# A change to a kernel

A Trainium2 kernel in raw Bass. Each change is traced through the code before it is run; then its result is given, and at the end why.

## The inputs

The reference program's inputs, by name, type and shape:

~~~text
L0_attn_x: float32 [8, 512, 256]
L0_attn_Wqkv: float32 [256, 768]
L0_attn_Wo: float32 [256, 256]
L0_attn_bo: float32 [256]
L0_ffn_ln1_w: float32 [256]
L0_ffn_ln1_b: float32 [256]
L0_ffn_w_qkv: float32 [256, 768]
L0_ffn_w_proj: float32 [256, 256]
L0_ffn_ln2_w: float32 [256]
L0_ffn_ln2_b: float32 [256]
L0_ffn_gate_w: float32 [256, 8]
L0_ffn_gate_b: float32 [8]
L0_ffn_w1: float32 [8, 256, 1024]
L0_ffn_w2: float32 [8, 1024, 256]
~~~

## The kernel

This version passes the check below. Parts that the changes do not touch are left out, as marked.

~~~python
from contextlib import ExitStack
import numpy as np
import concourse.bass as bass
from concourse import mybir
FP32 = mybir.dt.float32
BF16 = mybir.dt.bfloat16
I32 = mybir.dt.int32
U32 = mybir.dt.uint32
ALU = mybir.AluOpType
ACT = mybir.ActivationFunctionType
AX = mybir.AxisListType
BATCH, T, D, H = 8, 512, 256, 16
HD = D // H
P = 128
TT = T // P
KD = D // P
HALF = HD // 2
E = 8
HEADS_AT_ONCE = 4
GROUPS = H // HEADS_AT_ONCE
QUADS = GROUPS * TT
CHUNKS = QUADS * HEADS_AT_ONCE
VW = 32
VS = HD + 1
Q_SLOTS = (0, 1, 2, 0, 1, 0)
K_SLOTS = (0, 0, 0, 1, 1, 2)
STACK = HD * len(Q_SLOTS)
ROW_STEP = 2 * len(Q_SLOTS)
NEG = 3
STACK_DMAS = 2 * len(Q_SLOTS)
F = 4 * D
KF = F // P
TILES = BATCH * T // P + E - 1
LOG_P = P.bit_length() - 1
EPS = 1e-5
SCALE = 1.0 / HD ** 0.5
ROOM = BATCH * T
ROW = 2 * D + 1
ROUTE_STEPS = 10
SPLIT_STEPS = 7
MAX_LEAD = 6
ROWS_AHEAD = 4
PROBS = 4
LAST_A = BATCH - 1
STAGES = 2 * BATCH + 2
PROJECTED = (
    dict(T0=(0, 0), T1=(0, 2), qA=(1, 3), qB=(2, 2), kA=(3, 3), kB=(4, 2), sq=(4, 2), nq=(5, 3),
         sk=(6, 0), uq=(6, 2), hq=(6, 3), nk=(7, 0), lq=(7, 1), uk=(8, 1), hk=(8, 2), lk=(9, 0),
         V0=(12, 0), V1=(14, 0)),
    dict(T0=(-2, 2), T1=(-1, 2), qA=(0, 2), qB=(1, 3), kA=(3, 1), mq=(3, 0), kB=(4, 3), mk=(6, 0),
         V0=(8, 2), V1=(12, 2), NG0=(14, 2)))
ATTENDED = (
    dict(TO0=(7, 3), TO1=(11, 3), TO2=(15, 3)),
    dict(NG1=(2, 1), NG2=(6, 1), TO0=(7, 3), NG3=(10, 1), TO1=(11, 3), TO2=(15, 3)))
FINISHED = (
    dict(TO3=(2, 3), TP0=(4, 0), TP1=(6, 3), WO0=(9, 3), WO1=(10, 2), R1=(11, 1), N10=(12, 0),
         N11=(12, 2), R2=(13, 1), N20=(14, 0), N21=(14, 2)),
    dict(TO3=(2, 3), TP0=(4, 0), TP1=(4, 3), WO0=(5, 3), WO1=(7, 0), R2=(8, 0), N20=(8, 2),
         N21=(9, 0), HT0=(10, 3), GT0=(11, 1), HT1=(12, 1), GT1=(12, 3), RT=(14, 0)))
PE_LAG = ({}, {})
ACT_LAG = (dict(other=1), dict(other=1))
DVE_LAG = (dict(other=0), dict(qA=3, qB=3, kA=3, kB=3, other=0))
POOL_LAG = (dict(other=0), dict(other=0))
SP_LAG = (dict(other=0), dict(mk=3, other=0))
PROJ_BANK = ("T0", "T1", "qA", "qB", "kA", "kB", "nq", "nk", "V0", "V1")
OUT_BANK = ("TO", "TP", "WO", "HT", "GT", "RT", "NG")
PARTS_OF = (("qA", "qB"), ("kA", "kB"))
def second(b):
    return b >= BATCH
def batches(n):
    there = lambda b: b if 0 <= b < 2 * BATCH else None
    return there(n), there(n - 1), there(n - 2)
def tasks(n, q, j, lag):
    now, found = CHUNKS * n + HEADS_AT_ONCE * q + j, []
    for stage in (n - 1, n, n + 1):
        projected, attended, finished = batches(stage)
        for b, places in ((finished, FINISHED), (attended, ATTENDED), (projected, PROJECTED)):
            if b is not None:
                late = lag[second(b)]
                found += [(name, b) for name, (quad, chunk) in places[second(b)].items()
                          if CHUNKS * stage + HEADS_AT_ONCE * quad + chunk
                          + late.get(name, late.get("other", 0)) == now]
    return found
class Ring:
    def __init__(self, name, banks, sem):
        self.banks, self.uses = banks, {}
# ... lines 87 to 89 left out
    def add(self, b, use, i):
        self.uses[b, use] = (len(self.uses) + 1, i, self.used[i])
        self.used[i] += 1
    def bank(self, b, use):
        return self.banks[self.uses[b, use][1]]
    def drain_sem(self, b, use):
        return self.drained[self.uses[b, use][1]]
    def free(self, b, use):
        _, i, before = self.uses[b, use]
        return self.drained[i], before
    def full(self, b, use):
        return self.filled, self.uses[b, use][0]
    def empty(self, b, use):
        _, i, before = self.uses[b, use]
        return self.drained[i], before + 1
def wait(eng, sem, value):
    if value > 0:
        eng.wait_ge(sem, value)
def program(nc, x, w_qkv1, w_o1, b_o, ln1_w, ln1_b, w_qkv2, w_o2, ln2_w, ln2_b, gate_w, gate_b,
            w1, w2, cos_t, sin_t, head_sum, ident, route_consts, out):
    ctx = ExitStack()
    with ctx:
        def sb(name, shape, dt=FP32):
            return ctx.enter_context(nc.sbuf_tensor(name, shape, dt))
        sems = {}
        def sem(name):
            if name not in sems:
                sems[name] = ctx.enter_context(nc.semaphore(name))
            return sems[name]
        def dram(name, shape, dt=FP32):
            return nc.dram_tensor(name, shape, dt).ap()
        x1_dram = dram("x1_dram", [BATCH, T, D])
        h1_dram = dram("h1_dram", [BATCH, T, D])
        rows_dram = dram("rows_dram", [E * ROOM + P, ROW])
        out_rows = dram("out_rows", [BATCH * T + P, D])
        psum = [ctx.enter_context(nc.psum_tensor(f"bank{i}", [P, T], FP32)) for i in range(8)]
        ident_sb = sb("ident_sb", [P, P])
        ident_bf = sb("ident_bf", [P, P], BF16)
        head_sum_sb = sb("head_sum_sb", [P, P])
        cos_sb = sb("cos_sb", [P, T])
        sin_sb = sb("sin_sb", [P, T])
        wqkv_sb = sb("wqkv_sb", [P, 2, KD, 3 * D])
# ... lines 132 to 134 left out
        gate_b_sb = sb("gate_b_sb", [P, E])
        eps_sb = sb("eps_sb", [P, 2])
        logits = sb("logits", [P, TT, E])
        def carve(space, pieces):
            at, got = 0, []
            for dims, shape, dt in pieces:
                n = int(np.prod(list(shape.values()))) * (1 if dt == FP32 else 2) // (
                    1 if dt == FP32 else 4)
                piece = space[:, at:at + n]
                if dt != FP32:
                    piece = piece.bitcast(dt)
                got.append(piece.rearrange(f"p ({dims}) -> p {dims}", **shape))
                at += n
            assert at <= space.shape[1], (at, space.shape)
            return got
        w1_space = sb("w1_space", [P, E * KD * F])
        w2_space = sb("w2_space", [P, E * KF * D])
        work_space = sb("work_space", [P, 7680])
        q_stack, k_stack = carve(w1_space, [("s h t", dict(s=2, h=H, t=T), BF16)] * 2)
        probs, v_aug, oT, onT = carve(w2_space, [
            ("s j t", dict(s=PROBS, j=HEADS_AT_ONCE, t=T), FP32),
            ("s n", dict(s=2, n=TT * H * VS + VW - VS), FP32),
            ("a t", dict(a=1, t=T), FP32),
            ("u t k c", dict(u=2, t=2, k=KD, c=P), FP32)])
        oT = oT[:, 0, :]
        trig, rest = carve(w2_space[:, (E - 2) * KF * D:], [
            ("n t", dict(n=4, t=T), FP32), ("a c t", dict(a=2, c=2, t=T), FP32)])
        x_sb, res_sb, xT, sq, rs, parts = carve(work_space, [
            ("t d", dict(t=TT, d=D), FP32), ("t d", dict(t=TT, d=D), FP32),
            ("k t", dict(k=KD, t=T), FP32), ("c t", dict(c=2, t=T), FP32),
            ("a t", dict(a=1, t=T), FP32),
            ("a n c t", dict(a=2, n=3, c=2, t=T), BF16)])
        rs = rs[:, 0, :]
        (w1_sb,) = carve(w1_space, [("e k f", dict(e=E, k=KD, f=F), FP32)])
        (w2_sb,) = carve(w2_space, [("e k d", dict(e=E, k=KF, d=D), FP32)])
        w1_odd, z_sb = carve(wqkv_sb[:, :, :, :].rearrange("p a k n -> p (a k n)"), [
            ("k f", dict(k=KD, f=F), FP32), ("s d", dict(s=2, d=D), FP32)])
# ... lines 172 to 180 left out
        rank_c, room_c, tile_c, tok_c, pad_c = (
            route_c[:, lo:hi] for lo, hi in zip(at[:-1].tolist(), at[1:].tolist()))
# ... lines 183 to 202 left out
        row_sb = sb("row_sb", [P, TT, ROW])
# ... lines 204 to 210 left out
        pad_set = sem("pad_set")
        tiles_ready = sem("tiles_ready")
        padded = sem("padded")
# ... lines 214 to 229 left out
        on = sb("on", [P, TT, D])
# ... lines 231 to 235 left out
        pool_cell = sb("pool_cell", [P, 2])
        negm = sb("negm", [P, TT, HEADS_AT_ONCE])
        neg_rest = sb("neg_rest", [P, TT, HEADS_AT_ONCE])
        neg_parts = sb("neg_parts", [P, TT, NEG, HEADS_AT_ONCE], BF16)
        neg_T = sb("neg_T", [NEG * HEADS_AT_ONCE, T], BF16)
        consts_in = sem("consts_in")
        later_in = sem("later_in")
        consts_set = sem("consts_set")
        pool_set = sem("pool_set")
        neg_step = sem("neg_step")
        neg_ready = sem("neg_ready")
        neg_in = sem("neg_in")
        x_in = sem("x_in")
        res_in = sem("res_in")
        res_ready = sem("res_ready")
        sq_done = sem("sq_done")
        rot_done = sem("rot_done")
        rs_ready = sem("rs_ready")
        high_done = sem("high_done")
        mid_done = sem("mid_done")
        p_step = sem("p_step")
        parts_ready = sem("parts_ready")
        stack_in = [sem("q_in"), sem("k_in")]
# ... lines 259 to 270 left out
        h_ready = sem("h_ready")
        x_out = [sem("x_out0"), sem("x_out1")]
        h_out = [sem("h_out0"), sem("h_out1")]
        N_FIRST, N_LATER, N_CONST_OPS = 7, 12, 4
        st_banks, mx_banks, pv_bank = psum[0:4], (psum[3], psum[7]), psum[6]
        p_ring = Ring("proj", [psum[4]], sem)
        o_ring = Ring("out", [psum[5], psum[7]], sem)
        mx_ring = Ring("max", mx_banks, sem)
        for n in range(-1, STAGES + 1):
            for q in range(QUADS):
                for j in range(HEADS_AT_ONCE):
                    for name, b in tasks(n, q, j, PE_LAG):
                        if name in PROJ_BANK:
                            p_ring.add(b, name, 0)
                        elif name[:2] in OUT_BANK:
                            o_ring.add(b, name, len(o_ring.uses) % 2 if n <= LAST_A else 0)
        for b in range(BATCH, 2 * BATCH):
# ... lines 288 to 290 left out
        def st_bank(b, c):
            if b < LAST_A:
                return st_banks[c % 4], CHUNKS * b + c - 3
            return st_banks[(CHUNKS * (b - LAST_A) + c) % 3], CHUNKS * b + c - 2
        def tiles(ap, b):
            return ap[b].rearrange("(t p) d -> p t d", p=P)
        def pair_of(ap, b, u):
            return ap[b, 2 * u * P:2 * (u + 1) * P, :].rearrange("(t p) d -> p t d", p=P)
        def max_tiles(n, q):
            projected, attended, _ = batches(n)
            b, at = (projected, q - QUADS + MAX_LEAD)
            if at < 0:
                b, at = attended, at + QUADS
            if b is None or not second(b):
                return []
            return [(b, at // TT, HEADS_AT_ONCE * (at % TT) + j) for j in range(HEADS_AT_ONCE)]
        def split_group(n, q):
            projected, attended, _ = batches(n)
            b, at = (projected, q - QUADS + MAX_LEAD)
            if at <= 0:
                b, at = attended, at + QUADS
            if b is None or not second(b) or at % TT:
                return []
            return [(b, at // TT - 1)]
# ... lines 315 to 324 left out
        def r_count(b, which):
            return 2 * b + which if not second(b) else 2 * BATCH + (b - BATCH) + 1
        block = ctx.enter_context(nc.Block())
        @block.tensor
        def _(pe):
            pe.wait_ge(consts_in, 16 * N_FIRST)
            pe.wait_ge(consts_set, N_CONST_OPS)
            def score(b, c):
                q, j = c // HEADS_AT_ONCE, c % HEADS_AT_ONCE
                g, kt = q // TT, q % TT
                rows = STACK + (NEG if second(b) else 0)
                if c == 0:
                    for arrived in stack_in:
                        pe.wait_ge(arrived, 16 * STACK_DMAS * (b + 1))
                if second(b) and j == 0 and kt == 0:
                    pe.wait_ge(neg_in, 16 * GROUPS * (b - BATCH) + 16 * (g + 1))
                bank, read = st_bank(b, c)
                wait(pe, exps, read)
                nc.tensor.matmul(bank[:, :],
                                 k_stack[0:rows, b % 2, HEADS_AT_ONCE * g + j,
                                         kt * P:(kt + 1) * P],
                                 q_stack[0:rows, b % 2, HEADS_AT_ONCE * g + j, :],
                                 start=True, stop=True).then_inc(scores, 1)
# ... lines 348 to 374 left out
            def task(name, b):
# ... lines 376 to 382 left out
                bank = ring.bank(b, name)
                wait(pe, *ring.free(b, name))
                if name in ("T0", "T1"):
                    pe.wait_ge(x_in, 16 * b + 16)
                    for t in range(TT):
                        last = nc.tensor.transpose(bank[:, t * P:(t + 1) * P],
                                                   x_sb[:, t, u * P:(u + 1) * P], ident_sb[:, :])
                elif name in ("qA", "qB", "kA", "kB"):
                    if name == "qA":
                        pe.wait_ge(*ring.empty(b, "T0"))
                        pe.wait_ge(*ring.empty(b, "T1"))
                    c = ("qA", "qB", "kA", "kB").index(name)
                    for k in range(KD):
                        last = nc.tensor.matmul(bank[:, :],
                                                wqkv_sb[:, second(b), k, c * P:(c + 1) * P],
                                                xT[:, k, :], start=(k == 0), stop=(k == KD - 1))
                elif name in ("nq", "nk"):
                    pe.wait_ge(sq_done, 2 * b + (1 if name == "nq" else 2))
                    for k in range(2):
                        last = nc.tensor.matmul(bank[:, :], head_sum_sb[:, :], sq[:, k, :],
                                                start=(k == 0), stop=(k == 1))
                elif name in ("V0", "V1"):
                    for j in range(2):
                        tt = 2 * u + j
                        for k in range(KD):
                            last = nc.tensor.matmul(bank[:, j * D:(j + 1) * D],
                                                    xT[:, k, tt * P:(tt + 1) * P],
                                                    wqkv_sb[:, second(b), k, 2 * D:3 * D],
                                                    start=(k == 0), stop=(k == KD - 1))
                elif kind == "TO":
# ... lines 413 to 462 left out
            for n in range(-1, STAGES + 1):
                projected, attended, finished = batches(n)
                if n == 1:
                    pe.wait_ge(later_in, 16 * N_LATER)
                    pe.wait_ge(pool_set, 2)
                for q in range(QUADS):
                    largest = max_tiles(n, q)
                    for j in range(HEADS_AT_ONCE):
# ... lines 471 to 502 left out
            def expert_of(j):
                return pe.value_load(tile_expert[0:1, j:j + 1], min_val=0, max_val=E - 1)
            def down(j, e):
                pe.wait_ge(gelu_done, 2 * j + 2)
                wait(pe, sum_done, j - 1)
                for k in range(KF):
                    last = nc.tensor.matmul(
                        psum[5 + j % 2][:, 0:D], hidT[:, j % 2, k, :],
                        w2_sb[:, bass.ds(e, 1), k, :].rearrange("p a d -> p (a d)"),
                        start=(k == 0), stop=(k == KF - 1))
                last.then_inc(down_done, 1)
# ... lines 514 to 522 left out
            down(TILES - 1, expert_of(TILES - 1))
        @block.scalar
        def _(act):
            nc.scalar.preload_act_table_set("natural_log_exp_and_others")
            def exp(b, c):
                q, j = c // HEADS_AT_ONCE, c % HEADS_AT_ONCE
                act.wait_ge(scores, CHUNKS * b + (c + 1))
                if j == 0:
                    wait(act, pv_done, QUADS * b + q + 1 - PROBS)
                nc.scalar.activation(probs[:, q % PROBS, j, :], st_bank(b, c)[0][:, :],
                                     ACT.Exp, scale=SCALE).then_inc(exps, 1)
# ... lines 534 to 616 left out
                    act.dma_start(dst[:, e, :, :], src[e].rearrange("(k p) f -> p k f", p=P)
                                  ).then_inc(weights_in[which], 16)
            def load_x(b):
                if b:
                    act.wait_ge(*p_ring.full(b - 1, "T1"))
                if second(b):
                    for stored in h_out:
                        act.wait_ge(stored, 16 * (b - BATCH + 1))
                act.dma_start(x_sb[:, :, :], tiles(h1_dram if second(b) else x, b % BATCH)
                              ).then_inc(x_in, 16)
            def load_residual(b):
                if b:
                    act.wait_ge(*o_ring.empty(b - 1, "WO1"))
                if second(b):
                    for stored in x_out:
                        act.wait_ge(stored, 16 * (b - BATCH + 1))
                    wait(act, sum_ready, 2 * (b - BATCH))
                act.dma_start(res_sb[:, :, :], tiles(x1_dram if second(b) else x, b % BATCH)
                              ).then_inc(res_in, 16)
            load_x(0)
            act.wait_ge(consts_set, N_CONST_OPS)
            last = 2 * BATCH - 1
            for n in range(-1, STAGES + 1):
                projected, attended, finished = batches(n)
# ... lines 641 to 683 left out
        @block.vector
        def _(dve):
            ve = nc.vector
            dve.wait_ge(consts_in, 16 * N_FIRST)
            ve.tensor_copy(ident_bf[:, :], ident_sb[:, :]).then_inc(consts_set, 1)
            ve.tensor_copy(row_sb[:, 0, 2 * D:ROW].bitcast(U32), pad_c
                           ).then_inc(pad_set, 1)
            ve.memset(eps_sb[:, 0:1], EPS).then_inc(consts_set, 1)
            ve.memset(eps_sb[:, 1:2], 1e-6).then_inc(consts_set, 1)
            ve.memset(ones_sb[:, :], 1.0)
            ve.memset(one_hot[:, TT, :], 0.0)
            ve.memset(ones_bf[:, :], 1.0).then_inc(consts_set, 1)
            stepped = [0]
            def stepping(op):
                op.then_inc(dve_step, 1)
                stepped[0] += 1
            def all_steps():
                dve.wait_ge(dve_step, stepped[0])
# ... lines 702 to 749 left out
            def routing_step(b, k, op):
                op.then_inc(route_step, 1)
                dve.wait_ge(route_step, ROUTE_STEPS * b + k)
            def over(ap, n):
                return ap.unsqueeze(1).to_broadcast([P, n, E])
# ... lines 755 to 766 left out
            def rows_of_tokens(b, own):
                ring = o_ring
                sums = ring.bank(b, "RT")
                dve.wait_ge(*ring.full(b, "RT"))
                wait(dve, rows_free, own)
                ve.tensor_copy(row_sb[:, :, 2 * D].bitcast(U32), token[:, :]
                               ).then_inc(route_step, 1)
                routing_step(own, 6, ve.tensor_tensor(
                    slot3[:, :, :], sums[:, 0:TT * E].rearrange("p (t e) -> p t e", t=TT),
                    over(next_row[:, 0:E], TT), ALU.add))
                ve.tensor_tensor(next_row[:, 0:E], next_row[:, 0:E], sums[:, TT * E:(TT + 1) * E],
                                 ALU.add).then_inc(ring.drain_sem(b, "RT"), 1)
                ve.tensor_scalar(token[:, :], token[:, :], float(T), None, ALU.add
                                 ).then_inc(route_step, 1)
                routing_step(own, 8, ve.tensor_tensor(slot3[:, :, :], slot3[:, :, :],
                                                    one_hot[:, 0:TT, :], ALU.mult))
                routing_step(own, 9, ve.tensor_reduce(slot_f[:, :], slot3[:, :, :], axis=AX.X,
                                                    op=ALU.add))
                routing_step(own, 10, ve.tensor_copy(slot_u[:, :], slot_f[:, :]))
                dve.wait_ge(*ring.empty(b, "RT"))
                ve.memset(wait_cell[:, :], 0.0).then_inc(slots_ready, 1)
# ... lines 788 to 794 left out
            def normalise(dst, which, t):
                return ve.tensor_scalar(dst, xo[:, t, :], mv[:, which, t, 0:1],
                                        rstd[:, which, t:t + 1], ALU.subtract, ALU.mult)
            def task(name, b):
                kind, u = name[:2], int(name[-1]) if name[-1].isdigit() else 0
                p, o = p_ring, o_ring
                if name in ("T0", "T1") and not second(b):
                    dve.wait_ge(*p.full(b, name))
                    ve.tensor_copy(xT[:, u, :], p.bank(b, name)[:, :]
                                   ).then_inc(p.drain_sem(b, name), 1)
                elif name in ("qA", "qB", "kA", "kB"):
                    qk, half = "qk".index(name[0]), "AB".index(name[1])
                    bank = p.bank(b, name)
                    if not second(b):
                        dve.wait_ge(*p.full(b, name))
                        wait(dve, rot_done, 2 * b + qk)
                        first, then = (sin_sb, cos_sb) if half else (cos_sb, sin_sb)
                        ve.tensor_tensor(trig[:, 2 * half, :], bank[:, :], first[:, :], ALU.mult)
                        ve.tensor_tensor(trig[:, 2 * half + 1, :], bank[:, :], then[:, :],
                                         ALU.mult).then_inc(p.drain_sem(b, name), 1)
                    else:
                        dve.wait_ge(high_done, 4 * (b - BATCH) + (2 * qk + half + 1))
# ... lines 817 to 884 left out
                    rows_of_tokens(b, b - BATCH)
            for n in range(-1, STAGES + 1):
                if n == 1:
                    dve.wait_ge(later_in, 16 * N_LATER)
                    ve.tensor_copy(earlier_bf[:, :], route_c[:, 0:P])
                    ve.tensor_copy(next_row[:, :], room_c)
                    ve.tensor_copy(token[:, :], tok_c)
                    dve.wait_ge(padded, 16 * (E + 1))
                for q in range(QUADS):
                    for b, g in split_group(n, q):
                        neg_split(b, g)
# ... lines 896 to 984 left out
        def _(pool):
            pool.memset(row_sb[:, 0, 0:2 * D], 0.0).then_inc(pad_set, 1)
            pool.memset(v_aug[:, :, :], 1.0).then_inc(pool_set, 1)
            pool.wait_ge(pool_set, 1)
            pool.memset(k_stack[STACK:STACK + NEG, :, :, :], 1.0).then_inc(pool_set, 1)
            pool.wait_ge(pool_set, 2)
            pool.memset(pool_cell[:, :], 0.0).then_inc(pool_set, 1)
            pool.wait_ge(pool_set, 3)
            pool.wait_ge(consts_in, 16 * N_FIRST)
            def task(name, b):
                kind, u = name[:2], int(name[-1]) if name[-1].isdigit() else 0
                if name in ("qB", "kB") and not second(b):
                    qk = "qk".index(name[0])
                    for half in PARTS_OF[qk]:
                        pool.wait_ge(*p_ring.empty(b, half))
                    wait(pool, parts_ready, 2 * b + (qk - 1))
                    pool.tensor_tensor(rest[:, qk, 0, :], trig[:, 0, :], trig[:, 2, :],
                                       ALU.subtract)
                    pool.tensor_tensor(rest[:, qk, 1, :], trig[:, 1, :], trig[:, 3, :], ALU.add
                                       ).then_inc(rot_done, 1)
                elif name in ("lq", "lk", "mq", "mk"):
                    qk = "qk".index(name[1])
                    pool.wait_ge(mid_done, 2 * b + (qk + 1))
                    pool.tensor_tensor(parts[:, qk, 2, :, :], rest[:, qk, :, :],
                                       parts[:, qk, 1, :, :], ALU.subtract
                                       ).then_inc(parts_ready, 1)
                elif name == "TO3" and not second(b):
                    pool.wait_ge(res_in, 16 * b + 16)
                    pool.tensor_tensor(res_sb[:, :, :], res_sb[:, :, :],
                                       rows_sb[:, 0:1, :].to_broadcast([P, TT, D]), ALU.add
                                       ).then_inc(res_ready, 1)
                elif kind == "WO" and second(b):
                    pool.wait_ge(*o_ring.empty(b, name))
                    pool.tensor_tensor(row_sb[:, 2 * u:2 * u + 2, D:2 * D],
                                       res_sb[:, 2 * u:2 * u + 2, :], xo[:, 2 * u:2 * u + 2, :],
                                       ALU.add).then_inc(sum_ready, 1)
                elif name == "RT":
                    pool.wait_ge(h_ready, 2 * b + 2)
                    pool.wait_ge(sum_ready, 2 * (b - BATCH) + 2)
                    pool.wait_ge(slots_ready, b - BATCH + 1)
                    pool.tensor_tensor(pool_cell[:, 0:1], pool_cell[:, 0:1], pool_cell[:, 0:1],
                                       ALU.add)
                    for t in range(TT):
                        pool.indirect_dma_start(
                            rows_dram, bass.IndirectOffsetOnAxis(slot_u[:, t:t + 1], 0),
                            row_sb[:, t, :], None).then_inc(dispatched, 16)
                    pool.wait_ge(dispatched, 16 * TT * (b - BATCH) + 16 * TT)
                    pool.tensor_tensor(pool_cell[:, 1:2], pool_cell[:, 1:2], pool_cell[:, 1:2],
                                       ALU.add).then_inc(rows_free, 1)
                elif kind == "N2":
                    r = 3 if second(b) else 1
                    both = hn[:, 2 * u:2 * u + 2, :]
                    pool.wait_ge(hn_ready, TT * b + 2 * u + 2)
                    pool.tensor_tensor(both, both, rows_sb[:, r:r + 1, :].to_broadcast([P, 2, D]),
                                       ALU.mult).then_inc(hw_step, 1)
                    pool.wait_ge(hw_step, 2 * b + u + 1)
                    pool.tensor_tensor(both, both,
                                       rows_sb[:, r + 1:r + 2, :].to_broadcast([P, 2, D]),
                                       ALU.add).then_inc(h_ready, 1)
            for n in range(-1, STAGES + 1):
                if n == 1:
                    pool.wait_ge(later_in, 16 * N_LATER)
                    pool.wait_ge(padded, 16 * (E + 1))
                for q in range(QUADS):
                    for j in range(HEADS_AT_ONCE):
                        for name, b in tasks(n, q, j, POOL_LAG):
# ... lines 1051 to 1059 left out
                    o_sb[:, s, :], None).then_inc(out_stored[s], 16)
        @block.sync
        def _(sp):
            first = (
                (ident_sb[:, :], ident),
                (wqkv_sb[:, 0, 0, :], w_qkv1[0:P, :]), (wqkv_sb[:, 0, 1, :], w_qkv1[P:D, :]),
                (cos_sb[:, :], cos_t), (sin_sb[:, :], sin_t), (head_sum_sb[:, :], head_sum),
                (route_c[:, :], route_consts))
            later = (
                (wo_sb[:, 0, :, :], w_o1.rearrange("(k p) n -> p k n", p=P)),
# ... lines 1070 to 1074 left out
                (wqkv_sb[:, 1, 0, :], w_qkv2[0:P, :]), (wqkv_sb[:, 1, 1, :], w_qkv2[P:D, :]),
                (wo_sb[:, 1, :, :], w_o2.rearrange("(k p) n -> p k n", p=P)),
                (gate_w_sb[:, 0, :], gate_w[0:P, :]), (gate_w_sb[:, 1, :], gate_w[P:D, :]),
                (gate_b_sb[:, :], gate_b.partition_broadcast(P)))
            assert (len(first), len(later)) == (N_FIRST, N_LATER)
            for dst, src in first:
                sp.dma_start(dst, src).then_inc(consts_in, 16)
            for dst, src in later:
                sp.dma_start(dst, src).then_inc(later_in, 16)
            sp.wait_ge(pad_set, 2)
            for e in range(E + 1):
                sp.dma_start(rows_dram[e * ROOM:e * ROOM + P, :], row_sb[:, 0, :]
                             ).then_inc(padded, 16)
            def task(name, b):
                kind, u = name[:2], int(name[-1]) if name[-1].isdigit() else 0
                if name in ("lq", "lk", "mq", "mk"):
                    qk = "qk".index(name[1])
                    stack, slots = ((q_stack, Q_SLOTS), (k_stack, K_SLOTS))[qk]
                    sp.wait_ge(parts_ready, 2 * b + (qk + 1))
                    wait(sp, scores, CHUNKS * (b - 1))
                    for slot, part in enumerate(slots):
                        for half in range(2):
                            sp.dma_start(stack[2 * slot + half:STACK:ROW_STEP, b % 2, :, :],
                                         parts[:, qk, part, half, :]
                                         ).then_inc(stack_in[qk], 16)
                elif kind == "N1":
                    sp.wait_ge(x1_ready, TT * b + 2 * u + 2)
                    sp.dma_start(pair_of(x1_dram, b, u), xo[:, 2 * u:2 * u + 2, :]
                                 ).then_inc(x_out[u], 16)
                elif kind == "N2" and not second(b):
                    sp.wait_ge(h_ready, 2 * b + u + 1)
                    sp.dma_start(pair_of(h1_dram, b, u), hn[:, 2 * u:2 * u + 2, :]
                                 ).then_inc(h_out[u], 16)
                elif kind == "NG":
                    sp.wait_ge(*o_ring.empty(b, name))
                    sp.dma_start(q_stack[STACK:STACK + NEG, b % 2,
                                         HEADS_AT_ONCE * u:HEADS_AT_ONCE * (u + 1), :],
                                 neg_T[:, :]).then_inc(neg_in, 16)
            for n in range(-1, STAGES + 1):
                for q in range(QUADS):
                    for j in range(HEADS_AT_ONCE):
                        for name, b in tasks(n, q, j, SP_LAG):
                            task(name, b)
# ... lines 1118 to 1132 left out
def lay_out(**inputs):
    a = {k.removeprefix("L0_"): np.asarray(v) for k, v in inputs.items()}
    def columns(w):
        qk = w[:, :2 * D].reshape(D, 2, H, 2, HALF).transpose(0, 1, 3, 4, 2).reshape(D, 2 * D)
        return np.ascontiguousarray(np.concatenate([qk, w[:, 2 * D:]], axis=1))
    inv_freq = (1.0 / np.float32(10000.0) ** (np.arange(HALF, dtype=np.float32) / np.float32(HALF)))
    angles = (np.arange(T, dtype=np.float32)[None, :] * inv_freq.astype(np.float32)[:, None])
    table = lambda f: np.repeat(f(angles).astype(np.float32), H, axis=0)
    of_head = np.arange(P) % H
    return {
        "x": a["attn_x"], "w_qkv1": columns(a["attn_Wqkv"]), "w_o1": a["attn_Wo"],
        "b_o": a["attn_bo"], "ln1_w": a["ffn_ln1_w"], "ln1_b": a["ffn_ln1_b"],
        "w_qkv2": columns(a["ffn_w_qkv"]), "w_o2": a["ffn_w_proj"], "ln2_w": a["ffn_ln2_w"],
        "ln2_b": a["ffn_ln2_b"], "gate_w": a["ffn_gate_w"], "gate_b": a["ffn_gate_b"],
# ... lines 1147 to 1149 left out
        "route_consts": np.concatenate([
            np.triu(np.ones((P, P)), 1), np.tile(E - np.arange(E), (P, 1)),
            np.tile(ROOM * np.arange(E + 1), (P, 1)), np.tile(np.arange(TILES), (P, 1)),
            np.arange(P)[:, None] + P * np.arange(TT)[None, :],
            BATCH * T + np.arange(P)[:, None]], axis=1).astype(np.float32),
    }
def kernel(**inputs):
    import concourse.bacc as bacc
    from concourse.bass_utils import run_bass_kernel_spmd
    nc = bacc.Bacc("TRN2", target_bir_lowering=False, num_devices=1)
    arrays, args = {}, {}
    for name, a in lay_out(**inputs).items():
        a = np.ascontiguousarray(a)
        arrays[f"in_{name}_dram"] = a
        args[name] = nc.dram_tensor(f"in_{name}_dram", a.shape, mybir.dt.from_np(a.dtype),
                                    kind="ExternalInput").ap()
    args["out"] = nc.dram_tensor("out_0_dram", (BATCH, T, D), FP32, kind="ExternalOutput").ap()
    program(nc, **args)
    return run_bass_kernel_spmd(nc, [arrays], core_ids=[0]).results[0]["out_0_dram"]
~~~

## The check

Each version is built for the chip and then run in the instruction-level simulator with its race detector on. The run must end, and the outputs must be finite and agree with the reference within bounds. A version can fail by a data race, a semaphore race, a deadlock, NaN or inf, wrong values, a read of memory that it has not written, or a refusal by the build. The simulator fills memory that was never written with NaN and refuses most reads of bytes that still belong to an earlier tile. The race detector takes semaphore waits and drains, with what follows from them, as order. Queue order serves between TensorE's matmuls and transposes, except in the row-tile case below; on another engine it does not order a compute instruction's write after an earlier compute instruction's read, whatever the distance. It also counts as data races, when nothing orders them, two engines on one PSUM bank and 32-partition quadrant, reads included; two matmuls from different row tiles of one tiling mode into one bank and quadrant; and two Pool instructions in which different Q7 cores both read or both write the same 16 partitions, the cores being counted from each operand's start partition. A wait on an engine's compute instruction covers its earlier compute instructions. Most reads of SBUF or PSUM bytes last written under another tensor's name are refused, padding included.

## Change 1, to the kernel above

~~~diff
--- before.py
+++ after.py
@@ -44,8 +44,8 @@
 LAST_A = BATCH - 1
 STAGES = 2 * BATCH + 2
 PROJECTED = (
-    dict(T0=(0, 0), T1=(0, 2), qA=(1, 3), qB=(2, 2), kA=(3, 3), kB=(4, 2), sq=(4, 2), nq=(5, 3),
-         sk=(6, 0), uq=(6, 2), hq=(6, 3), nk=(7, 0), lq=(7, 1), uk=(8, 1), hk=(8, 2), lk=(9, 0),
+    dict(qA=(0, 3), qB=(1, 2), kA=(2, 3), kB=(3, 3), sq=(3, 3), aq=(4, 3), nq=(5, 3), sk=(6, 0),
+         uq=(6, 3), hq=(7, 0), ak=(7, 1), nk=(8, 0), lq=(7, 2), uk=(9, 0), hk=(9, 1), lk=(9, 3),
          V0=(12, 0), V1=(14, 0)),
     dict(T0=(-2, 2), T1=(-1, 2), qA=(0, 2), qB=(1, 3), kA=(3, 1), mq=(3, 0), kB=(4, 3), mk=(6, 0),
          V0=(8, 2), V1=(12, 2), NG0=(14, 2)))
@@ -105,8 +105,8 @@
 def wait(eng, sem, value):
     if value > 0:
         eng.wait_ge(sem, value)
-def program(nc, x, w_qkv1, w_o1, b_o, ln1_w, ln1_b, w_qkv2, w_o2, ln2_w, ln2_b, gate_w, gate_b,
-            w1, w2, cos_t, sin_t, head_sum, ident, route_consts, out):
+def program(nc, x, x_t, w_qkv1, w_o1, b_o, ln1_w, ln1_b, w_qkv2, w_o2, ln2_w, ln2_b, gate_w, gate_b,
+            w1, w2, cos_t, sin_t, head_sum, ident, route_consts, ones_pairs, out):
     ctx = ExitStack()
     with ctx:
         def sb(name, shape, dt=FP32):
@@ -159,12 +159,14 @@
         oT = oT[:, 0, :]
         trig, rest = carve(w2_space[:, (E - 2) * KF * D:], [
             ("n t", dict(n=4, t=T), FP32), ("a c t", dict(a=2, c=2, t=T), FP32)])
-        x_sb, res_sb, xT, sq, rs, parts = carve(work_space, [
-            ("t d", dict(t=TT, d=D), FP32), ("t d", dict(t=TT, d=D), FP32),
+        x_space, res_sb, xT, sq, rs, parts = carve(work_space, [
+            ("a n", dict(a=1, n=TT * D), FP32), ("t d", dict(t=TT, d=D), FP32),
             ("k t", dict(k=KD, t=T), FP32), ("c t", dict(c=2, t=T), FP32),
             ("a t", dict(a=1, t=T), FP32),
             ("a n c t", dict(a=2, n=3, c=2, t=T), BF16)])
         rs = rs[:, 0, :]
+        x_sb = x_space[:, 0, :].rearrange("p (t d) -> p t d", t=TT)
+        xT_of_x = x_space[:, 0, :].rearrange("p (k t) -> p k t", k=KD)
         (w1_sb,) = carve(w1_space, [("e k f", dict(e=E, k=KD, f=F), FP32)])
         (w2_sb,) = carve(w2_space, [("e k d", dict(e=E, k=KF, d=D), FP32)])
         w1_odd, z_sb = carve(wqkv_sb[:, :, :, :].rearrange("p a k n -> p (a k n)"), [
@@ -238,17 +240,21 @@
         neg_rest = sb("neg_rest", [P, TT, HEADS_AT_ONCE])
         neg_parts = sb("neg_parts", [P, TT, NEG, HEADS_AT_ONCE], BF16)
         neg_T = sb("neg_T", [NEG * HEADS_AT_ONCE, T], BF16)
+        w_in = sem("w_in")
+        trig_in = sem("trig_in")
         consts_in = sem("consts_in")
+        ident_ready = sem("ident_ready")
         later_in = sem("later_in")
         consts_set = sem("consts_set")
         pool_set = sem("pool_set")
         neg_step = sem("neg_step")
         neg_ready = sem("neg_ready")
         neg_in = sem("neg_in")
-        x_in = sem("x_in")
+        x_in = [sem("x_in0"), sem("x_in1")]
         res_in = sem("res_in")
         res_ready = sem("res_ready")
         sq_done = sem("sq_done")
+        sq_added = sem("sq_added")
         rot_done = sem("rot_done")
         rs_ready = sem("rs_ready")
         high_done = sem("high_done")
@@ -271,9 +277,9 @@
         h_ready = sem("h_ready")
         x_out = [sem("x_out0"), sem("x_out1")]
         h_out = [sem("h_out0"), sem("h_out1")]
-        N_FIRST, N_LATER, N_CONST_OPS = 7, 12, 4
+        N_FIRST, N_LATER, N_CONST_OPS = 5, 13, 3
         st_banks, mx_banks, pv_bank = psum[0:4], (psum[3], psum[7]), psum[6]
-        p_ring = Ring("proj", [psum[4]], sem)
+        p_ring = Ring("proj", [psum[i] for i in (4, 0, 1, 2, 3, 5, 6, 7)], sem)
         o_ring = Ring("out", [psum[5], psum[7]], sem)
         mx_ring = Ring("max", mx_banks, sem)
         for n in range(-1, STAGES + 1):
@@ -281,7 +287,7 @@
                 for j in range(HEADS_AT_ONCE):
                     for name, b in tasks(n, q, j, PE_LAG):
                         if name in PROJ_BANK:
-                            p_ring.add(b, name, 0)
+                            p_ring.add(b, name, 0 if b else len(p_ring.uses))
                         elif name[:2] in OUT_BANK:
                             o_ring.add(b, name, len(o_ring.uses) % 2 if n <= LAST_A else 0)
         for b in range(BATCH, 2 * BATCH):
@@ -292,6 +298,10 @@
             if b < LAST_A:
                 return st_banks[c % 4], CHUNKS * b + c - 3
             return st_banks[(CHUNKS * (b - LAST_A) + c) % 3], CHUNKS * b + c - 2
+        def x_transposed(b):
+            return xT if second(b) or b % 2 else xT_of_x
+        def trig_of(b, qk):
+            return probs[:, 0, :, :] if b == 0 and qk else trig
         def tiles(ap, b):
             return ap[b].rearrange("(t p) d -> p t d", p=P)
         def pair_of(ap, b, u):
@@ -327,8 +337,7 @@
         block = ctx.enter_context(nc.Block())
         @block.tensor
         def _(pe):
-            pe.wait_ge(consts_in, 16 * N_FIRST)
-            pe.wait_ge(consts_set, N_CONST_OPS)
+            pe.wait_ge(w_in, 16 * KD)
             def score(b, c):
                 q, j = c // HEADS_AT_ONCE, c % HEADS_AT_ONCE
                 g, kt = q // TT, q % TT
@@ -383,30 +392,34 @@
                 bank = ring.bank(b, name)
                 wait(pe, *ring.free(b, name))
                 if name in ("T0", "T1"):
-                    pe.wait_ge(x_in, 16 * b + 16)
+                    pe.wait_ge(x_in[b % 2], 16 * (b // 2) + 16)
                     for t in range(TT):
                         last = nc.tensor.transpose(bank[:, t * P:(t + 1) * P],
                                                    x_sb[:, t, u * P:(u + 1) * P], ident_sb[:, :])
                 elif name in ("qA", "qB", "kA", "kB"):
-                    if name == "qA":
+                    if name == "qA" and second(b):
                         pe.wait_ge(*ring.empty(b, "T0"))
                         pe.wait_ge(*ring.empty(b, "T1"))
+                    elif name == "qA":
+                        pe.wait_ge(x_in[b % 2], 16 * (b // 2) + 16)
                     c = ("qA", "qB", "kA", "kB").index(name)
                     for k in range(KD):
                         last = nc.tensor.matmul(bank[:, :],
                                                 wqkv_sb[:, second(b), k, c * P:(c + 1) * P],
-                                                xT[:, k, :], start=(k == 0), stop=(k == KD - 1))
+                                                x_transposed(b)[:, k, :],
+                                                start=(k == 0), stop=(k == KD - 1))
                 elif name in ("nq", "nk"):
-                    pe.wait_ge(sq_done, 2 * b + (1 if name == "nq" else 2))
-                    for k in range(2):
-                        last = nc.tensor.matmul(bank[:, :], head_sum_sb[:, :], sq[:, k, :],
-                                                start=(k == 0), stop=(k == 1))
+                    if b == 0 and name == "nq":
+                        pe.wait_ge(consts_in, 16 * N_FIRST)
+                    pe.wait_ge(sq_added, 2 * b + (1 if name == "nq" else 2))
+                    last = nc.tensor.matmul(bank[:, :], head_sum_sb[:, :], sq[:, 0, :],
+                                            start=True, stop=True)
                 elif name in ("V0", "V1"):
                     for j in range(2):
                         tt = 2 * u + j
                         for k in range(KD):
                             last = nc.tensor.matmul(bank[:, j * D:(j + 1) * D],
-                                                    xT[:, k, tt * P:(tt + 1) * P],
+                                                    x_transposed(b)[:, k, tt * P:(tt + 1) * P],
                                                     wqkv_sb[:, second(b), k, 2 * D:3 * D],
                                                     start=(k == 0), stop=(k == KD - 1))
                 elif kind == "TO":
@@ -464,7 +477,9 @@
                 projected, attended, finished = batches(n)
                 if n == 1:
                     pe.wait_ge(later_in, 16 * N_LATER)
-                    pe.wait_ge(pool_set, 2)
+                    pe.wait_ge(consts_set, N_CONST_OPS)
+                    pe.wait_ge(ident_ready, 1)
+                    pe.wait_ge(pool_set, 1)
                 for q in range(QUADS):
                     largest = max_tiles(n, q)
                     for j in range(HEADS_AT_ONCE):
@@ -523,7 +538,6 @@
             down(TILES - 1, expert_of(TILES - 1))
         @block.scalar
         def _(act):
-            nc.scalar.preload_act_table_set("natural_log_exp_and_others")
             def exp(b, c):
                 q, j = c // HEADS_AT_ONCE, c % HEADS_AT_ONCE
                 act.wait_ge(scores, CHUNKS * b + (c + 1))
@@ -617,13 +631,17 @@
                     act.dma_start(dst[:, e, :, :], src[e].rearrange("(k p) f -> p k f", p=P)
                                   ).then_inc(weights_in[which], 16)
             def load_x(b):
-                if b:
+                if b > BATCH:
                     act.wait_ge(*p_ring.full(b - 1, "T1"))
+                elif b > 1:
+                    act.wait_ge(*p_ring.full(b - 2, "V1"))
                 if second(b):
                     for stored in h_out:
                         act.wait_ge(stored, 16 * (b - BATCH + 1))
-                act.dma_start(x_sb[:, :, :], tiles(h1_dram if second(b) else x, b % BATCH)
-                              ).then_inc(x_in, 16)
+                    act.dma_start(x_sb[:, :, :], tiles(h1_dram, b % BATCH)).then_inc(x_in[b % 2], 16)
+                else:
+                    act.dma_start(x_transposed(b)[:, :, :], x_t[b].rearrange("(k p) t -> p k t", p=P)
+                                  ).then_inc(x_in[b % 2], 16)
             def load_residual(b):
                 if b:
                     act.wait_ge(*o_ring.empty(b - 1, "WO1"))
@@ -634,6 +652,9 @@
                 act.dma_start(res_sb[:, :, :], tiles(x1_dram if second(b) else x, b % BATCH)
                               ).then_inc(res_in, 16)
             load_x(0)
+            act.dma_start(cos_sb[:, :], cos_t).then_inc(trig_in, 16)
+            act.dma_start(sin_sb[:, :], sin_t).then_inc(trig_in, 16)
+            nc.scalar.preload_act_table_set("natural_log_exp_and_others")
             act.wait_ge(consts_set, N_CONST_OPS)
             last = 2 * BATCH - 1
             for n in range(-1, STAGES + 1):
@@ -684,15 +705,12 @@
         @block.vector
         def _(dve):
             ve = nc.vector
-            dve.wait_ge(consts_in, 16 * N_FIRST)
-            ve.tensor_copy(ident_bf[:, :], ident_sb[:, :]).then_inc(consts_set, 1)
-            ve.tensor_copy(row_sb[:, 0, 2 * D:ROW].bitcast(U32), pad_c
-                           ).then_inc(pad_set, 1)
             ve.memset(eps_sb[:, 0:1], EPS).then_inc(consts_set, 1)
             ve.memset(eps_sb[:, 1:2], 1e-6).then_inc(consts_set, 1)
             ve.memset(ones_sb[:, :], 1.0)
             ve.memset(one_hot[:, TT, :], 0.0)
             ve.memset(ones_bf[:, :], 1.0).then_inc(consts_set, 1)
+            dve.wait_ge(trig_in, 32)
             stepped = [0]
             def stepping(op):
                 op.then_inc(dve_step, 1)
@@ -798,19 +816,21 @@
             def task(name, b):
                 kind, u = name[:2], int(name[-1]) if name[-1].isdigit() else 0
                 p, o = p_ring, o_ring
-                if name in ("T0", "T1") and not second(b):
-                    dve.wait_ge(*p.full(b, name))
-                    ve.tensor_copy(xT[:, u, :], p.bank(b, name)[:, :]
-                                   ).then_inc(p.drain_sem(b, name), 1)
+                if name in ("aq", "ak"):
+                    dve.wait_ge(sq_done, 2 * b + ("qk".index(name[1]) + 1))
+                    ve.tensor_tensor(sq[:, 0, :], sq[:, 0, :], sq[:, 1, :], ALU.add
+                                     ).then_inc(sq_added, 1)
                 elif name in ("qA", "qB", "kA", "kB"):
                     qk, half = "qk".index(name[0]), "AB".index(name[1])
                     bank = p.bank(b, name)
                     if not second(b):
                         dve.wait_ge(*p.full(b, name))
-                        wait(dve, rot_done, 2 * b + qk)
+                        if b:
+                            dve.wait_ge(rot_done, 2 * b + qk)
+                        turned = trig_of(b, qk)
                         first, then = (sin_sb, cos_sb) if half else (cos_sb, sin_sb)
-                        ve.tensor_tensor(trig[:, 2 * half, :], bank[:, :], first[:, :], ALU.mult)
-                        ve.tensor_tensor(trig[:, 2 * half + 1, :], bank[:, :], then[:, :],
+                        ve.tensor_tensor(turned[:, 2 * half, :], bank[:, :], first[:, :], ALU.mult)
+                        ve.tensor_tensor(turned[:, 2 * half + 1, :], bank[:, :], then[:, :],
                                          ALU.mult).then_inc(p.drain_sem(b, name), 1)
                     else:
                         dve.wait_ge(high_done, 4 * (b - BATCH) + (2 * qk + half + 1))
@@ -885,10 +905,16 @@
                     rows_of_tokens(b, b - BATCH)
             for n in range(-1, STAGES + 1):
                 if n == 1:
+                    dve.wait_ge(consts_in, 16 * N_FIRST)
                     dve.wait_ge(later_in, 16 * N_LATER)
+                    dve.wait_ge(pad_set, 1)
+                    ve.tensor_copy(row_sb[:, 0, 2 * D:ROW].bitcast(U32), pad_c
+                                   ).then_inc(pad_set, 1)
+                    ve.tensor_copy(ident_bf[:, :], ident_sb[:, :]).then_inc(ident_ready, 1)
                     ve.tensor_copy(earlier_bf[:, :], route_c[:, 0:P])
                     ve.tensor_copy(next_row[:, :], room_c)
                     ve.tensor_copy(token[:, :], tok_c)
+                if n == 2:
                     dve.wait_ge(padded, 16 * (E + 1))
                 for q in range(QUADS):
                     for b, g in split_group(n, q):
@@ -986,11 +1012,8 @@
             pool.memset(row_sb[:, 0, 0:2 * D], 0.0).then_inc(pad_set, 1)
             pool.memset(v_aug[:, :, :], 1.0).then_inc(pool_set, 1)
             pool.wait_ge(pool_set, 1)
-            pool.memset(k_stack[STACK:STACK + NEG, :, :, :], 1.0).then_inc(pool_set, 1)
+            pool.memset(pool_cell[:, :], 0.0).then_inc(pool_set, 1)
             pool.wait_ge(pool_set, 2)
-            pool.memset(pool_cell[:, :], 0.0).then_inc(pool_set, 1)
-            pool.wait_ge(pool_set, 3)
-            pool.wait_ge(consts_in, 16 * N_FIRST)
             def task(name, b):
                 kind, u = name[:2], int(name[-1]) if name[-1].isdigit() else 0
                 if name in ("qB", "kB") and not second(b):
@@ -998,9 +1021,10 @@
                     for half in PARTS_OF[qk]:
                         pool.wait_ge(*p_ring.empty(b, half))
                     wait(pool, parts_ready, 2 * b + (qk - 1))
-                    pool.tensor_tensor(rest[:, qk, 0, :], trig[:, 0, :], trig[:, 2, :],
+                    turned = trig_of(b, qk)
+                    pool.tensor_tensor(rest[:, qk, 0, :], turned[:, 0, :], turned[:, 2, :],
                                        ALU.subtract)
-                    pool.tensor_tensor(rest[:, qk, 1, :], trig[:, 1, :], trig[:, 3, :], ALU.add
+                    pool.tensor_tensor(rest[:, qk, 1, :], turned[:, 1, :], turned[:, 3, :], ALU.add
                                        ).then_inc(rot_done, 1)
                 elif name in ("lq", "lk", "mq", "mk"):
                     qk = "qk".index(name[1])
@@ -1044,6 +1068,7 @@
             for n in range(-1, STAGES + 1):
                 if n == 1:
                     pool.wait_ge(later_in, 16 * N_LATER)
+                if n == 2:
                     pool.wait_ge(padded, 16 * (E + 1))
                 for q in range(QUADS):
                     for j in range(HEADS_AT_ONCE):
@@ -1060,10 +1085,13 @@
                     o_sb[:, s, :], None).then_inc(out_stored[s], 16)
         @block.sync
         def _(sp):
+            for k in range(KD):
+                sp.dma_start(wqkv_sb[:, 0, k, 0:2 * D], w_qkv1[k * P:(k + 1) * P, 0:2 * D]
+                             ).then_inc(w_in, 16)
             first = (
-                (ident_sb[:, :], ident),
-                (wqkv_sb[:, 0, 0, :], w_qkv1[0:P, :]), (wqkv_sb[:, 0, 1, :], w_qkv1[P:D, :]),
-                (cos_sb[:, :], cos_t), (sin_sb[:, :], sin_t), (head_sum_sb[:, :], head_sum),
+                (head_sum_sb[:, :], head_sum), (ident_sb[:, :], ident),
+                (wqkv_sb[:, 0, 0, 2 * D:3 * D], w_qkv1[0:P, 2 * D:3 * D]),
+                (wqkv_sb[:, 0, 1, 2 * D:3 * D], w_qkv1[P:D, 2 * D:3 * D]),
                 (route_c[:, :], route_consts))
             later = (
                 (wo_sb[:, 0, :, :], w_o1.rearrange("(k p) n -> p k n", p=P)),
@@ -1075,28 +1103,33 @@
                 (wqkv_sb[:, 1, 0, :], w_qkv2[0:P, :]), (wqkv_sb[:, 1, 1, :], w_qkv2[P:D, :]),
                 (wo_sb[:, 1, :, :], w_o2.rearrange("(k p) n -> p k n", p=P)),
                 (gate_w_sb[:, 0, :], gate_w[0:P, :]), (gate_w_sb[:, 1, :], gate_w[P:D, :]),
-                (gate_b_sb[:, :], gate_b.partition_broadcast(P)))
+                (gate_b_sb[:, :], gate_b.partition_broadcast(P)),
+                (w1_space[STACK:STACK + NEG, H * T:2 * H * T], ones_pairs))
             assert (len(first), len(later)) == (N_FIRST, N_LATER)
             for dst, src in first:
                 sp.dma_start(dst, src).then_inc(consts_in, 16)
             for dst, src in later:
                 sp.dma_start(dst, src).then_inc(later_in, 16)
-            sp.wait_ge(pad_set, 2)
-            for e in range(E + 1):
-                sp.dma_start(rows_dram[e * ROOM:e * ROOM + P, :], row_sb[:, 0, :]
-                             ).then_inc(padded, 16)
             def task(name, b):
                 kind, u = name[:2], int(name[-1]) if name[-1].isdigit() else 0
                 if name in ("lq", "lk", "mq", "mk"):
                     qk = "qk".index(name[1])
                     stack, slots = ((q_stack, Q_SLOTS), (k_stack, K_SLOTS))[qk]
-                    sp.wait_ge(parts_ready, 2 * b + (qk + 1))
                     wait(sp, scores, CHUNKS * (b - 1))
-                    for slot, part in enumerate(slots):
-                        for half in range(2):
-                            sp.dma_start(stack[2 * slot + half:STACK:ROW_STEP, b % 2, :, :],
-                                         parts[:, qk, part, half, :]
-                                         ).then_inc(stack_in[qk], 16)
+                    for part in range(3):
+                        if part == 0 and second(b):
+                            sp.wait_ge(high_done, 4 * (b - BATCH) + (2 * qk + 2))
+                        elif part == 0:
+                            sp.wait_ge(p_step, 2 * SPLIT_STEPS * b + (SPLIT_STEPS * qk + 4))
+                        elif part == 1:
+                            sp.wait_ge(mid_done, 2 * b + (qk + 1))
+                        else:
+                            sp.wait_ge(parts_ready, 2 * b + (qk + 1))
+                        for slot in range(len(slots)):
+                            for half in range(2 if slots[slot] == part else 0):
+                                sp.dma_start(stack[2 * slot + half:STACK:ROW_STEP, b % 2, :, :],
+                                             parts[:, qk, part, half, :]
+                                             ).then_inc(stack_in[qk], 16)
                 elif kind == "N1":
                     sp.wait_ge(x1_ready, TT * b + 2 * u + 2)
                     sp.dma_start(pair_of(x1_dram, b, u), xo[:, 2 * u:2 * u + 2, :]
@@ -1111,6 +1144,11 @@
                                          HEADS_AT_ONCE * u:HEADS_AT_ONCE * (u + 1), :],
                                  neg_T[:, :]).then_inc(neg_in, 16)
             for n in range(-1, STAGES + 1):
+                if n == 1:
+                    sp.wait_ge(pad_set, 2)
+                    for e in range(E + 1):
+                        sp.dma_start(rows_dram[e * ROOM:e * ROOM + P, :], row_sb[:, 0, :]
+                                     ).then_inc(padded, 16)
                 for q in range(QUADS):
                     for j in range(HEADS_AT_ONCE):
                         for name, b in tasks(n, q, j, SP_LAG):
@@ -1140,7 +1178,7 @@
     table = lambda f: np.repeat(f(angles).astype(np.float32), H, axis=0)
     of_head = np.arange(P) % H
     return {
-        "x": a["attn_x"], "w_qkv1": columns(a["attn_Wqkv"]), "w_o1": a["attn_Wo"],
+        "x": a["attn_x"], "x_t": a["attn_x"].transpose(0, 2, 1), "w_qkv1": columns(a["attn_Wqkv"]), "w_o1": a["attn_Wo"],
         "b_o": a["attn_bo"], "ln1_w": a["ffn_ln1_w"], "ln1_b": a["ffn_ln1_b"],
         "w_qkv2": columns(a["ffn_w_qkv"]), "w_o2": a["ffn_w_proj"], "ln2_w": a["ffn_ln2_w"],
         "ln2_b": a["ffn_ln2_b"], "gate_w": a["ffn_gate_w"], "gate_b": a["ffn_gate_b"],
@@ -1152,6 +1190,7 @@
             np.tile(ROOM * np.arange(E + 1), (P, 1)), np.tile(np.arange(TILES), (P, 1)),
             np.arange(P)[:, None] + P * np.arange(TT)[None, :],
             BATCH * T + np.arange(P)[:, None]], axis=1).astype(np.float32),
+        "ones_pairs": np.full((NEG, H * T), 0x3F803F80, np.uint32).view(np.float32),
     }
 def kernel(**inputs):
     import concourse.bacc as bacc
~~~

### Trace

1. Inventory, in diff order.
 - `PROJECTED[0]` loses T0/T1, gains aq/ak, and moves its slots.
 - `program` gains `x_t` and `ones_pairs`.
 - `x_space` gets two views, `x_sb` and `xT_of_x`.
 - New semaphores: `w_in`, `trig_in`, `ident_ready`, two `x_in`, `sq_added`.
 - Counts become 5, 13, 3. `p_ring` gets eight banks, with batch 0 spread over them.
 - `x_transposed` and `trig_of` are added.
 - PE: start waits, operand of q/k/V, and nq/nk as one matmul. ACT: `load_x`, cos/sin loads, later table preload.
 - DVE: constants move to n==1, aq/ak, `turned`, padded wait at n==2. Pool: k_stack memset dropped, waits moved.
 - SP: split weight loads, ones by DMA, parts sent separately, padding at n==1. Host: two arrays.

2. Counts. `first` holds head_sum, ident, two V slices and route: 5. `later` goes from 12 to 13. `consts_set` is raised by eps 0, eps 1 and ones_bf: 3. ones_sb and one_hot precede ones_bf on DVE, so the last increment covers them. `w_in` reaches 32 = 16*KD; `trig_in` reaches 32 from cos and sin. All agree.

3. Weights and constants at the first read. PE passes `w_in` with columns 0:512 loaded; qA..kB read c*128 up to 512. Does V0 read columns 512:768 too early? Batch 0's nq waits `consts_in` 80 and precedes V0 (5,3 against 12,0), covering the V slices and head_sum. cos/sin are read by the first-half DVE branch after `trig_in`. Later transposes by ident_sb come after the same wait.

4. x. `xT_of_x` is 2*512 = 1024 columns, the same as TT*D = 1024. `x_t[b]` is [256,512], rearranged to [128,2,512], which fits. Batch 0 uses x_space, 1 uses xT, 2 uses x_space. `load_x(2)` waits for V1 of batch 0, the last PE reader; load 7 waits for V1 of 5. Load 8 takes the `elif` (8 > 8 is false), waits for V1 of 6, and overwrites x_space, which batch 7 does not use. Load 9 waits for T1 of 8. Semaphore values: b=8 waits 16*4+16 = 80, and loads 0,2,4,6,8 give 80; b=9 likewise on the other. Earlier loads of one parity have been consumed before the next is issued, so counts do not mix.

5. Could batch 8's transposed copy overwrite xT while V1 of batch 7 reads it? V1 of 7 is issued at stage 7 (14,0), T0 of 8 at (14,2). The Trainium skill, TensorE page, says matmuls start and complete in program order; a copy that needs T0's full count therefore follows V1's reads. The copying lines for the second half are not printed.

6. Banks for batch 0. Uses are qA, qB, kA, kB, nq, nk, V0, V1, index 0..7, so banks 4,0,1,2,3,5,6,7. Batch 1 returns to index 0: its qA waits `drained[0]` ≥ 1, from batch 0's qA. Stage 0 has no attended batch, so no scores share banks. In stage 1 `score(0,0)` takes bank 0 with read = -3, so no wait on exps. Is qB's reader done? `stack_in` for q and k must first reach 192, and those DMAs follow parts, which follow qB, kA, kB and both norms. That orders banks 0,1,2,3 and 5.

7. Banks 6 and 7 (V0, V1). Bank 6 becomes `pv_bank`, 7 an out bank first used by TO1 at (11,3). Their reuse must follow the copies into v_aug. Formerly batch 1's next use of the single bank also waited for V1's drain; that implicit order is now gone for batch 0. `pv_quad` and the V copies are left out, so whether it names V0/V1 explicitly cannot be seen; no printed line shows it unordered.

8. `trig_of(0,1)` is `probs[:,0]`, [128,4,512] fp32, columns 0:2048 of w2_space; trig starts at 6*8*256 = 12288. v_aug begins at 8192, so Pool's memset is apart. DVE writes kA/kB there and Pool reads after both empties. Could exp(0,0) overwrite it? It waits `scores`, which waits k's `stack_in`, which waits `parts_ready` from the same Pool engine after the rotation. Ordered. Batch 1's q waits `rot_done` 2, its k waits 3, protecting trig.

9. Squares. ACT fills `sq`, DVE aq waits `sq_done` 2b+1, adds half 1 into half 0, and raises `sq_added`; nq waits 2b+1 and multiplies half 0 only. Is the sum the same? head_sum of two halves added first is linear, so yes. The next square of k at (6,0) must follow nq (5,3); the guard is in left-out lines, but nq itself now follows DVE's reads. Queue order has no cycle: kB (3,3), aq (4,3), nq (5,3), sk (6,0) with lag 1, ak (7,1), nk (8,0).

10. Ones. q_stack takes 8192 fp32 columns and k_stack 8192:16384. The DMA targets `w1_space[96:99, 8192:16384]` from [3,8192]; 0x3F803F80 is two bf16 ones. The tensor name is the same. Stack DMAs stop at row 96. Batches 0..7 read 96 rows; PE waits `later_in` 208 at n==1, long before batch 8.

11. Padding. Pool's memset raises `pad_set` to 1, DVE waits 1 and copies pad_c, giving 2, then SP issues nine DMAs. DVE and Pool wait 144 at n==2. The first finished batch is at stage 2, so printed row_sb or hn writers come later. DVE reaches n==1 without SP's padding or PE's stage 1, so `ident_ready` and `pad_set` close no cycle.

12. Pool's v_aug memset is count 1; pool_cell is count 2. PE waits 1. Does the V copy still follow the memset once DVE's k rotation drops `rot_done`? aq waits `sq_done`, from squares of Pool's rotated result, so Pool's earlier memset is behind DVE and ACT by V0.

13. SP parts. Q slots (0,1,2,0,1,0) give 3+2+1 slots times 2 = 12 DMAs; K is the same, so `STACK_DMAS` holds. Second half: part 0 waits high_done 2qk+2, both halves. First half: `p_step` offset 4 of 7 must mean both high parts are written; `norm_and_split` is left out, so it is not judged. The scores wait for the reused b%2 slot comes first.

14. Weighing. Every printed chain closes. What remains is unseen: the second-half copies, the guard on `sq`, step 4 of `p_step`, and the V drain before pv. The riskiest printed access is the borrowed `probs[:,0]`, closed by `pe.wait_ge(arrived, 16 * STACK_DMAS * (b + 1))`. The forecast is a pass; if it fails, a data race at batch 0 is likeliest.

Verdict before the run: it passes the check (chance of passing: 80 in 100).

### Result

The version passed the check.

## Why change 1 passed

A near version failed with a semaphore race:

~~~text
SemaphoreRace: PE (I-54) waits for semaphore $139 x_in >= 16, which can be met by Activation (I-9845) (incremented it to 16) and also by Activation (I-9850) (incremented it to 32): on hardware the wait may pass after either.
~~~

From that version to this one:

~~~diff
--- before.py
+++ after.py
@@ -251,5 +251,5 @@
         neg_ready = sem("neg_ready")
         neg_in = sem("neg_in")
-        x_in = sem("x_in")
+        x_in = [sem("x_in0"), sem("x_in1")]
         res_in = sem("res_in")
         res_ready = sem("res_ready")
@@ -393,5 +393,5 @@
                 wait(pe, *ring.free(b, name))
                 if name in ("T0", "T1"):
-                    pe.wait_ge(x_in, 16 * b + 16)
+                    pe.wait_ge(x_in[b % 2], 16 * (b // 2) + 16)
                     for t in range(TT):
                         last = nc.tensor.transpose(bank[:, t * P:(t + 1) * P],
@@ -402,5 +402,5 @@
                         pe.wait_ge(*ring.empty(b, "T1"))
                     elif name == "qA":
-                        pe.wait_ge(x_in, 16 * b + 16)
+                        pe.wait_ge(x_in[b % 2], 16 * (b // 2) + 16)
                     c = ("qA", "qB", "kA", "kB").index(name)
                     for k in range(KD):
@@ -639,8 +639,8 @@
                     for stored in h_out:
                         act.wait_ge(stored, 16 * (b - BATCH + 1))
-                    act.dma_start(x_sb[:, :, :], tiles(h1_dram, b % BATCH)).then_inc(x_in, 16)
+                    act.dma_start(x_sb[:, :, :], tiles(h1_dram, b % BATCH)).then_inc(x_in[b % 2], 16)
                 else:
                     act.dma_start(x_transposed(b)[:, :, :], x_t[b].rearrange("(k p) t -> p k t", p=P)
-                                  ).then_inc(x_in, 16)
+                                  ).then_inc(x_in[b % 2], 16)
             def load_residual(b):
                 if b:
~~~

The easiest place to break was the input load. The change gives batch 0 its own buffer (`xT_of_x`) and batch 1 another (`xT`), and `load_x` waits on the PE only from `elif b > 1`. So `load_x(0)` and `load_x(1)` can be in flight together.

The near version had both raise one `x_in`. Its message says that PE I-54, waiting for 16, can be met by Activation I-9845 or by I-9850. Likely these are the two loads, and I-54 the `qA` wait of batch 0. Had batch 1's increment met it, the matmul could read `xT_of_x` before its data landed. The deciding rule is in the message. The Trainium skill, page "DMA: Bandwidth & Descriptors", agrees: two DMAs in flight on one semaphore can fill each other's count.

`x_in = [sem("x_in0"), sem("x_in1")]` with `x_in[b % 2]` separates them. Within one parity, load 2 waits for V1 of batch 0, which the PE issues after batch 0's `qA` has passed 16. The same holds up to load 8, behind V1 of batch 6. Load 9 waits for T1 of batch 8, issued after batch 7's `qA` wait. Each value thus has one possible source. In the kernel before the change, `if b: act.wait_ge(*p_ring.full(b - 1, "T1"))` kept one load at a time, so a single `x_in` sufficed.

The trace in hindsight. The forecast was right. Step 4 decided it: it took the loads by parity, named V1 of batch b - 2 as the guard, and counted 80 for both b=8 and b=9. It did not single out loads 0 and 1 as the pair in flight together, and step 14 ranked `probs[:,0]` as riskier.



Steps 5, 7, 9 and 13 leaned on left-out lines: the second-half copies, the V drains before `pv_quad`, the guard on `sq`, and the `p_step` offset of 4. The pass settles these for the simulator and its race detector only; on a chip they are not run.

To carry over. When a change gives consecutive DMA loads separate buffers and drops the wait between them, check whether both can be in flight on one semaphore, and for each parity or slot find the wait that holds the next load until the earlier load has landed or its count was consumed.
